# A change to a kernel

A Trainium2 kernel in raw Bass for eight cores. Each change is traced through the code before it is run; then its result is given, and at the end why.

## The inputs

The reference program's inputs, by name, type and shape, before any split over the cores:

~~~text
L0_attn_a_x: float32 [4, 2048, 256]
L0_attn_a_Wq: float32 [256, 256]
L0_attn_a_Wk: float32 [256, 256]
L0_attn_a_Wv: float32 [256, 256]
L0_attn_a_Wo: float32 [256, 256]
L0_attn_b_Wq: float32 [256, 256]
L0_attn_b_bq: float32 [256]
L0_attn_b_Wk: float32 [256, 256]
L0_attn_b_bk: float32 [256]
L0_attn_b_Wv: float32 [256, 256]
L0_attn_b_bv: float32 [256]
L0_ffn_W_r: float32 [256, 256]
L0_ffn_W_k: float32 [256, 256]
L0_ffn_W_v: float32 [256, 256]
L0_ffn_mu_r: float32 [256]
L0_ffn_mu_k: float32 [256]
~~~

## The kernel

This version passes the check below. Parts that the changes do not touch are left out, as marked.

~~~python
from collections import namedtuple
from contextlib import ExitStack
import concourse.bass as bass
from concourse import mybir
F32 = mybir.dt.float32
BF16 = mybir.dt.bfloat16
ALU = mybir.AluOpType
ACT = mybir.ActivationFunctionType
AX = mybir.AxisListType
P = 128
NCORES = 8
B, T, C = 4, 2048, 256
H, D = 16, 16
CH = C // P
BANK = 512
G = 4
HG = H // G
VW = 32
W = 64
# ... lines 20 to 22 left out
QW, SEG_TILES = 116, 5
QSEG = QW * SEG_TILES
L = 2 * QSEG
QT = 2 * SEG_TILES
QUARTER = T // 4
FAR_PART = T // 2 - QSEG
FAR_WIDTH, FAR_TILES = FAR_PART // 4, 4
FAR = 2 * FAR_PART
NK = FAR + L
# ... lines 32 to 39 stand in the diff
              Chunk(FAR, QW, 3), Chunk(FAR + 3 * QW, QW, 2), Chunk(FAR + QSEG, QW, 3), Chunk(FAR + QSEG + 3 * QW, QW, 2)]
EXTRA_CHUNKS = 3
Q_PART = [0, 0, 1, 1, 0, 2]
K_PART = [0, 1, 0, 1, 2, 0]
NPRODUCTS = len(Q_PART)
NPROD = NPRODUCTS * D
# ... lines 46 to 48 left out
FULL_ROWS = NPROD + NPOS + 3
BAND_ROWS = NPROD + 3
def product_rows(s):
    return slice(s, NPROD, len(Q_PART))
def size(chunk):
    return chunk.width * chunk.tiles
def wait_past(eng, semaphore, count):
    if count > 0:
        eng.wait_ge(semaphore, count)
def wait_last(eng, semaphores, n, each):
    for i, s in enumerate(semaphores):
        wait_past(eng, s, each * len(range(i, n, len(semaphores))))
def fill_values(eng, tiles):
# ... lines 62 to 68 stand in the diff
    for c, ch in enumerate(chunks):
        which = [w for w, of in enumerate((ch.start >= first_query, ch.start < end_key)) if of]
        kinds = [(w, m) for m in range(CH) for w in which]
        for i, (which, m) in enumerate(kinds):
            items.append(Item(len(items), c, which, m, i == 3))
    of_chunk = [[it for it in items if it.chunk == c] for c in range(len(chunks))]
    def on_pool(n):
        return sum(not it.on_vector for it in items[:n])
    def on_dve(n):
        return sum(it.on_vector for it in items[:n])
    seen, pairs = set(), []
    covered = set()
    for c, ch in enumerate(chunks):
# ... lines 82 to 88 left out
    def sb(name, shape, dt=F32):
        return memory.enter_context(nc.sbuf_tensor(f"{stage}_{name}", shape, dt))
    def sem(name):
        return ctx.enter_context(nc.semaphore(f"{stage}_{name}"))
    def psum(name, shape):
        return memory.enter_context(nc.psum_tensor(f"{stage}_{name}", shape, F32))
# ... lines 95 to 98 left out
    else:
        w_sb = [sb(f"w{n}_sb", [P, CH, C]) for n in "qkv"]
        qk_bias = sb("qk_bias", [P, 2, CH])
        v_bias = sb("v_bias", [P, C])
# ... lines 103 to 115 left out
    part_tiles = [sb("parts", [P, slots, 3, columns], BF16), *kept_parts]
    parts = [tile[:, i] for tile in part_tiles for i in range(tile.shape[1])]
    slots = len(parts)
# ... lines 119 to 140 left out
    pool_low_done = sem("pool_low_done")
    dve_low_done = sem("dve_low_done")
    v_ready = sem("v_ready")
    v_done = sem("v_done")
    parts_stored = [sem(f"parts_stored{i}") for i in range(slots)]
    def rows_of(c):
        ch = chunks[c]
        if x_tiles is None:
# ... lines 149 to 155 stand in the diff
        n = sum(it.chunk < chunks_stored for it in items) + more
        for slot in range(slots):
            wait_past(eng, parts_stored[slot], stored(slot, n))
# ... lines 159 to 167 stand in the diff
            "(j p) c -> p j c", p=ch.width)).then_inc(x_loaded[c % X_BUFFERS], 16)
    def sync(sp, loads_after):
        if x_tiles is None:
            load_x(sp, 0)
        if not loaded:
            for w, src in zip((w_sb[1], w_sb[0], w_sb[2]), (weights[1], weights[0], weights[2])):
                sp.dma_start(w[:], src.rearrange("(h p) d -> p h d", p=P)).then_inc(w_loaded, 16)
# ... lines 175 to 197 stand in the diff
        gp.wait_ge(aggr_done, c + 1)
        gp.tensor_tensor(vareps[tiles], meanvar[(*tiles, 1)], eps[0:ch.width, 0:ch.tiles], ALU.add
                         ).then_inc(vareps_done, 1)
# ... lines 201 to 203 left out
    def pool_first(gp, c):
# ... lines 205 to 209 left out
    def pool(gp):
        def take_high(it):
            cols = size(chunks[it.chunk])
            gp.wait_ge(high_done, it.n + 1)
            gp.tensor_tensor(rest[:, it.n % 4, 0:cols], full[:, it.n % 4, 0:cols],
                             parts[it.n % slots][:, 0, 0:cols], ALU.subtract).then_inc(pool_rest_done, 1)
        def take_mid(it):
            cols = size(chunks[it.chunk])
            gp.wait_ge(mid_done, it.n + 1)
            gp.tensor_tensor(parts[it.n % slots][:, 2, 0:cols], rest[:, it.n % 4, 0:cols],
                             parts[it.n % slots][:, 1, 0:cols], ALU.subtract).then_inc(pool_low_done, 1)
# ... lines 221 to 230 left out
        ch = chunks[c]
# ... lines 232 to 244 left out
        ch = chunks[c]
# ... lines 246 to 252 left out
    def vector_first(dve, c):
        if c == 0 and not loaded:
            dve.memset(qk_bias[:], 0.0)
            dve.memset(v_bias[:], 0.0).then_inc(bias_set, 1)
# ... lines 257 to 259 left out
    def vector(dve):
        for c, ch in enumerate(chunks):
            for it in of_chunk[c]:
                dve.wait_ge(qk_ready, it.n + 1)
                if it.n >= 4:
                    if items[it.n - 4].on_vector:
                        dve.wait_ge(dve_low_done, on_dve(it.n - 3))
                    else:
                        dve.wait_ge(pool_low_done, on_pool(it.n - 3))
                dve.tensor_scalar(full[:, it.n % 4, 0:size(ch)], pQK[:, it.n % 4, 0:size(ch)],
                                  qk_bias[:, it.which, it.half:it.half + 1], 0.25 if it.which == 0 else 1.0,
                                  ALU.add, ALU.mult).then_inc(full_done, 1)
# ... lines 272 to 274 left out
            for it in own:
                dve.wait_ge(high_done, it.n + 1)
                dve.tensor_tensor(rest[:, it.n % 4, 0:size(ch)], full[:, it.n % 4, 0:size(ch)],
                                  parts[it.n % slots][:, 0, 0:size(ch)], ALU.subtract).then_inc(dve_rest_done, 1)
            for r in pairs_of[c]:
# ... lines 280 to 284 left out
                op.then_inc(v_done, 1)
            if c + 2 < len(chunks):
                normal(dve, c + 2)
            for it in own:
                dve.wait_ge(mid_done, it.n + 1)
                dve.tensor_tensor(parts[it.n % slots][:, 2, 0:size(ch)], rest[:, it.n % 4, 0:size(ch)],
                                  parts[it.n % slots][:, 1, 0:size(ch)], ALU.subtract).then_inc(dve_low_done, 1)
    def scalar(act):
# ... lines 293 to 301 left out
        def high(it):
            cols = size(chunks[it.chunk])
            act.wait_ge(full_done, it.n + 1)
            wait_past(act, parts_stored[it.n % slots], stored(it.n % slots, it.n))
            act.activation(parts[it.n % slots][:, 0, 0:cols], full[:, it.n % 4, 0:cols], ACT.Copy
                           ).then_inc(high_done, 1)
        def mid(it):
            cols = size(chunks[it.chunk])
            if it.on_vector:
                act.wait_ge(dve_rest_done, on_dve(it.n) + 1)
            else:
                act.wait_ge(pool_rest_done, on_pool(it.n) + 1)
# ... lines 314 to 327 left out
    def tensor(pe):
        def transpose(c):
            ch = chunks[c]
            pe.wait_ge(xn_done, c + 1)
            wait_past(pe, xnT_done, 2 * c)
            for h in range(CH):
                for j in range(ch.tiles):
                    mm = pe.transpose(pT[:, h, j * ch.width:(j + 1) * ch.width],
                                      xn[0:ch.width, c % 2, j, h * P:(h + 1) * P], ident[0:ch.width, 0:ch.width])
                mm.then_inc(xT_ready, 1)
# ... lines 338 to 340 left out
        for c, ch in enumerate(chunks):
# ... lines 342 to 350 left out
            for r in pairs_of[c]:
                wait_past(pe, v_done, r - 1)
                for a, (_, part, row, rows) in enumerate(pairs[r][1]):
                    for h in range(CH):
                        mm = pe.matmul(pV[part:part + rows, r % 2, a], xnT[:, h, row:row + rows], w_sb[2][:, h],
                                       start=(h == 0), stop=(h == CH - 1))
                mm.then_inc(v_ready, 1)
    def wait_psum_read(pe):
        pe.wait_ge(xnT_done, 2 * len(chunks))
        pe.wait_ge(full_done, len(items))
        pe.wait_ge(v_done, len(pairs))
# ... lines 362 to 368 stand in the diff
KEY_TILES = [(i * FAR_WIDTH, FAR_WIDTH) for i in range(2 * FAR_TILES)] + [(FAR + i * QW, QW) for i in range(QT)]
FIRST_TILE = (2 * FAR_TILES, FAR_TILES, 0)
Unit = namedtuple("Unit", "turn chunk start width lo tile diagonal first last")
def units_of(n):
    s, _ = TURNS[n]
    out = []
    for c, (tile0, tiles) in enumerate(Q_CHUNKS):
# ... lines 376 to 387 left out
def pieces_of(n):
    s, _ = TURNS[n]
    out = []
    for i in range(SEG_TILES):
        first = KEY_TILES[FIRST_TILE[s]][0]
        end = FAR_PART if s == EXTRA else FAR + (s * SEG_TILES + i + 1) * QW
        parts = -(-(end - first) // BANK)
# ... lines 395 to 410 left out
        target, first = spent + rate * cost, done
# ... lines 412 to 419 left out
RING_BANKS = 3
LEAD_BANKS = RING_BANKS + 4
# ... lines 422 to 424 left out
    out, place = [], lead
    for at in range(steps):
# ... lines 427 to 432 left out
def split_rows(dve, bank, rows, cols, n, place, max_parts, max_rest, ring_ready, ring_read, max_loaded, split_step):
    flipped = bank[0:rows, 0:cols]
    dve.wait_ge(ring_ready, place + 1)
    wait_past(dve, max_loaded, 48 * n)
    dve.tensor_copy(max_parts[:, 0], flipped).then_inc(split_step, 1)
    dve.wait_ge(split_step, 4 * n + 1)
    dve.tensor_tensor(max_rest[:, 0], flipped, max_parts[:, 0], ALU.subtract).then_inc(ring_read, 1)
    dve.wait_ge(ring_read, place + 1)
    dve.tensor_copy(max_parts[:, 1], max_rest[:, 0]).then_inc(split_step, 1)
    dve.wait_ge(split_step, 4 * n + 2)
    dve.tensor_tensor(max_rest[:, 1], max_rest[:, 0], max_parts[:, 1], ALU.subtract).then_inc(split_step, 1)
    dve.wait_ge(split_step, 4 * n + 3)
    dve.tensor_copy(max_parts[:, 2], max_rest[:, 1]).then_inc(split_step, 1)
def normalise(dve, bank, place, n, inv, o_rows, tile0, tiles, g, ring_ready, inv_done, ring_read):
    sums = bank[0:QW, 0:tiles * P].rearrange("p (j h d) -> p j h d", j=tiles, h=HG)
    dve.wait_ge(ring_ready, place + 1)
    dve.reciprocal(inv[:, 0:tiles], sums[:, :, :, D:D + 1]).then_inc(inv_done, 1)
# ... lines 450 to 453 left out
def project_and_attend_full(nc, stage, consts, ident, identb, q_extra, k_extra, project_into, load_later, q_parts,
                            k_parts, v_sb, o_rows):
    with ExitStack() as ctx:
        def sb(name, shape, dt=F32):
            return ctx.enter_context(nc.sbuf_tensor(f"{stage}_{name}", shape, dt))
        def sem(name):
            return ctx.enter_context(nc.semaphore(f"{stage}_{name}"))
        def psum(name, shape):
            return ctx.enter_context(nc.psum_tensor(f"{stage}_{name}", shape, F32))
        ROWS = HG * SEG_TILES
# ... lines 464 to 480 left out
        max_parts = sb("max_parts", [ROWS, 3, QW], BF16)
# ... lines 482 to 484 left out
        with ExitStack() as memory:
            projection = project_into(nc, ctx, memory, None)
# ... lines 487 to 498 left out
        max_loaded = sem("max_loaded")
# ... lines 500 to 506 left out
        split_step = sem("split_step")
# ... lines 508 to 513 left out
        N_C, N_QK = 4, (1 + NPRODUCTS, 1 + 2 * NPRODUCTS)
# ... lines 515 to 517 left out
        def queries(s, h, first, width, rows=FULL_ROWS):
            seg = q_extra[0:rows, 0] if s == EXTRA else q_local[0:rows, s]
            return seg[:, h, first:first + width]
        def keys(h, first, width, rows=FULL_ROWS):
            return (k_extra[0:rows, h, first:first + width] if first < FAR_PART else
                    k_local[0:rows, h, first - FAR_PART:first - FAR_PART + width])
# ... lines 524 to 549 left out
        def split_maxima(eng, n, place):
            eng.wait_ge(ring_read, place + 1)
            wait_past(eng, max_loaded, 48 * n)
            done = SPLIT_STEPS * n
            eng.tensor_copy(max_parts[:, 0], flipped[:, n % 2]).then_inc(split_step, 1)
            eng.wait_ge(split_step, done + 1)
            eng.tensor_tensor(max_rest[:, 0], flipped[:, n % 2], max_parts[:, 0], ALU.subtract).then_inc(split_step, 1)
            eng.wait_ge(split_step, done + 2)
            eng.tensor_copy(max_parts[:, 1], max_rest[:, 0]).then_inc(split_step, 1)
            eng.wait_ge(split_step, done + 3)
            eng.tensor_tensor(max_rest[:, 1], max_rest[:, 0], max_parts[:, 1], ALU.subtract).then_inc(split_step, 1)
            eng.wait_ge(split_step, done + 4)
            eng.tensor_copy(max_parts[:, 2], max_rest[:, 1]).then_inc(split_step, 1)
        block = ctx.enter_context(nc.Block())
        @block.sync
        def _(sp):
            def load_products(dst, part, heads, signal):
                by_depth = part.rearrange("(m d a) t -> m d a t", m=CH, d=D)
                for m in range(CH):
                    lo, hi = max(heads[0], m * HALF_HEADS), min(heads[1], (m + 1) * HALF_HEADS)
                    if lo < hi:
                        sp.dma_start(dst[:, lo:hi], by_depth[m, :, lo - m * HALF_HEADS:hi - m * HALF_HEADS]
                                     ).then_inc(signal, 16)
            def load_keys(dst, first, end, heads, signal):
                lo, hi = heads
                sp.dma_start(dst[NPROD:FULL_ROWS, lo:hi], consts["k_fixed"][:, first:end].rearrange(
                    "r (a t) -> r a t", a=1).to_broadcast([NPOS + 3, hi - lo, end - first])).then_inc(signal, 16)
                for s in range(NPRODUCTS):
                    load_products(dst[product_rows(s)], k_parts[K_PART[s], :, first:end], heads, signal)
            def load_queries(dst, s, heads, signal):
                lo, hi = heads
                cols = slice(s * QSEG, (s + 1) * QSEG)
                sp.dma_start(dst[NPROD:NPROD + NPOS, lo:hi], consts["q_fixed"][lo:hi, :, cols].rearrange(
                    "h r t -> r h t")).then_inc(signal, 16)
                for s in range(NPRODUCTS):
                    load_products(dst[product_rows(s)], q_parts[Q_PART[s], :, cols], heads, signal)
            def fix_extra():
                sp.dma_start(k_extra[NPROD:FULL_ROWS], consts["k_fixed"][:, 0:FAR_PART].rearrange(
                    "r (a t) -> r a t", a=1).to_broadcast([NPOS + 3, H, FAR_PART])).then_inc(extra_fixed, 16)
                sp.dma_start(q_extra[NPROD:NPROD + NPOS, 0], consts["q_fixed"][:, :, EXTRA * QSEG:(EXTRA + 1) * QSEG
                    ].rearrange("h r t -> r h t")).then_inc(extra_fixed, 16)
            def load_masks():
                for dst, name in ((identb, "identb"), (mask_q, "mask_q"), (mask_k, "mask_k"), (unmerged, "unmerged")):
# ... lines 593 to 599 stand in the diff
                load_queries(q_local[:, 1], 1, HEADS[i], q_loaded[1][i])
            for i in range(2):
                load_queries(q_local[:, 0], 0, HEADS[i], q_loaded[0][i])
            sp.wait_ge(p_used, STARTS[G])
# ... lines 604 to 606 left out
        def _(pool):
            fill_values(pool, v_sb[:, FILL_SPLIT:]).then_inc(filled, 1)
# ... lines 609 to 613 left out
            def merge(k, i, place):
# ... lines 615 to 617 left out
                pool.wait_ge(weights_done, LOCAL_TURNS.index(unit.turn) + 1)
# ... lines 619 to 631 left out
            def store_max(n):
                s, g = TURNS[n]
                pool.wait_ge(split_step, SPLIT_STEPS * (n + 1))
                for part in range(3):
                    row = FULL_ROWS - 3 + part
                    at = slice(row, row + 1)
                    seg = q_extra[at, 0] if s == EXTRA else q_local[at, s]
                    pool.dma_start(seg[:, g * HG:(g + 1) * HG].rearrange("r h (t q) -> r (h t) q", q=QW),
                                   max_parts[:, part]).then_inc(max_loaded, 16)
# ... lines 641 to 650 left out
        def _(pe):
# ... lines 652 to 655 left out
            projection.wait_psum_read(pe)
            def wait_loaded(s, first_group):
                i = 0 if first_group else 1
                if s == EXTRA:
                    projection.wait_stored(pe, EXTRA_CHUNKS)
                    pe.wait_ge(extra_fixed, 32)
                else:
                    pe.wait_ge(k_loaded[i], 16 * N_QK[i])
                    pe.wait_ge(q_loaded[s][i], 16 * N_QK[i])
            def piece_into(bank, p):
                s, g = TURNS[p.turn]
                h, rows = g * HG + p.head, FULL_ROWS - 3
# ... lines 668 to 673 left out
            def flip_maxima(bank, n):
                pe.wait_ge(negmax_done, n + 1)
                pe.transpose(bank[0:ROWS, 0:QW], negmax[:, n], ident[0:QW, 0:QW]).then_inc(ring_ready, 1)
# ... lines 677 to 683 left out
            def use_ring(use):
                wait_past(pe, ring_read, max(lead, use.place - RING_BANKS + 1))
                bank = pM[:, use.place % RING_BANKS]
                if use.kind == "piece":
                    s, g = TURNS[use.what.turn]
                    if (s, g == 0) not in waited:
                        waited.add((s, g == 0))
# ... lines 691 to 709 left out
            def values(u):
                unit = UNITS[u]
                g, rows = TURNS[unit.turn].group, KEY_TILES[unit.tile][1]
                pe.wait_ge(p_ready, 2 * u + 2)
                if unit.first:
                    wait_past(pe, o_copied, sum(end < u for end in CHUNK_ENDS))
# ... lines 716 to 725 left out
            for at, uses in enumerate(uses_at):
                pieces = [use for use in uses if use.kind == "piece"]
                if at < len(UNITS):
# ... lines 729 to 732 left out
                    if at in STARTS:
                        pe.wait_ge(max_loaded, 48 * (UNITS[at].turn + 1))
# ... lines 735 to 746 left out
        def _(act):
            def copy_sums(end):
                width = UNITS[end].width
                act.wait_ge(p_used, end + 1)
# ... lines 751 to 755 left out
            for u, unit in enumerate(UNITS):
                rows = KEY_TILES[unit.tile][1]
# ... lines 758 to 762 left out
                for pair in range(2):
                    act.wait_ge(s_ready, 2 * u + pair + 1)
                    act.activation(probs[0:rows, u % 2, 2 * pair:2 * pair + 2, unit.lo:unit.width],
                                   pS[0:rows, pair, :, unit.lo:unit.width], ACT.Exp).then_inc(p_ready, 1)
# ... lines 767 to 770 left out
        def _(dve):
# ... lines 772 to 778 left out
            def compare_maxima(n):
# ... lines 780 to 782 left out
                dve.tensor_scalar(extra_max[:], negmax[:, g], unmerged[:, s:s + 1], None, ALU.add).then_inc(merge_step, 1)
# ... lines 784 to 789 left out
            def weigh(bank, place, i):
# ... lines 791 to 798 left out
                dve.wait_ge(weights_done, LOCAL_TURNS.index(unit.turn) + 1)
                wait_past(dve, merge_done, 4 * local_ends.index(i) - 2)
                dve.tensor_tensor(own_part[:, 0:tiles], sums, weight(i, 0), ALU.mult).then_inc(ring_read, 1)
                if i == local_ends[-1]:
# ... lines 803 to 807 left out
                    dve.reciprocal(inv[:, 0:tiles], merged[:, 0:tiles, :, D:D + 1]).then_inc(last_step, 1)
                    dve.wait_ge(last_step, 2)
                    dve.tensor_tensor(*divided(i), ALU.mult)
            def take_maxima(bank, n, place):
                dve.wait_ge(ring_ready, place + 1)
                wait_past(dve, split_step, SPLIT_STEPS * (n - 1))
# ... lines 814 to 816 left out
            fill_values(dve, v_sb[:, 0:FILL_SPLIT]).then_inc(filled, 1)
# ... lines 818 to 826 left out
            for at, uses in enumerate(uses_at):
# ... lines 828 to 835 left out
                for use in uses:
                    bank = pM[:, use.place % RING_BANKS]
                    if use.kind == "turn":
                        weigh(bank, use.place, use.what)
                        read = use.place + 1
                    elif use.kind == "flip":
                        take_maxima(bank, use.what, use.place)
                        read = use.place + 1
BT = -(-L // P)
LAST_Q = L - (BT - 1) * P
KPAD = W + L + W
# ... lines 847 to 857 stand in the diff
        def sem(name):
            return ctx.enter_context(nc.semaphore(f"{stage}_{name}"))
        def psum(name, shape):
# ... lines 861 to 874 stand in the diff
            last = mix_last_into(nc, ctx, ctx, memory)
        with ExitStack() as memory:
            feed_forward = mix_into(nc, ctx, memory, memory)
        q_op = sb("q_op", [BAND_ROWS, H, BT * P], BF16)
        k_op = sb("k_op", [BAND_ROWS, H, KPAD], BF16)
        pS = psum("pS", [P, 2, HG, 2 * P])
# ... lines 881 to 889 stand in the diff
        o_ready = sem("o_ready")
        ring_ready = sem("ring_ready")
        ring_read = sem("ring_read")
        negmax_done = sem("negmax_done")
# ... lines 894 to 900 stand in the diff
            i = i % LEAD_BANKS
            return pM[:, i] if i < RING_BANKS else pS_banks[i - RING_BANKS]
        finish = BT - 5
        lead_pieces = sorted(BAND_PIECES, key=lambda p: p[1])
        first_late = next(i for i, (_, t) in enumerate(lead_pieces) if (t + 2) * P + W > LAST_CHUNK)
        lead = len(lead_pieces) + 1
        steps = G * BT + 3
        pieces_at = {}
        for g in range(1, G):
            first, end = (g - 2) * BT + finish + 1 if g > 1 else 0, (g - 1) * BT + finish + 1
            cuts = [len(BAND_PIECES) * k // (end - first) for k in range(end - first + 1)]
            for k in range(end - first):
                pieces_at[first + k] = [(g, *p) for p in BAND_PIECES[cuts[k]:cuts[k + 1]]]
        turn_at = {g * BT + end + 3: [(g, v)] for g in range(G) for v, end in enumerate(BAND_ENDS)}
        uses_at = ring_uses(pieces_at, turn_at, {(g - 1) * BT + finish + 1: [g] for g in range(1, G)}, steps, lead)
        first_sums = (G - 1, 0)
        ring_end = uses_at[-1][-1].place + 1
        blocks = [(0, 4), (4, 4), (8, 2)]
        def q_rows(t):
# ... lines 920 to 962 stand in the diff
            def norm_first(c):
                if c > 0:
                    projection.pool_first(pool, c - 1)
            feed_forward.pool(pool, norm_first)
            projection.pool(pool)
            pool.memset(maxes[:], 0.0)
            pool.memset(k_op[:, :, 0:W], 0.0)
            pool.memset(k_op[:, :, W + L:], 0.0).then_inc(pads_set, 1)
            projection.wait_done(pool)
            last.pool(pool, lambda c: None)
        @block.tensor
        def _(pe):
            feed_forward.tensor(pe)
            feed_forward.wait_psum_read(pe)
            projection.tensor(pe)
            projection.wait_psum_read(pe)
            pe.wait_ge(pads_set, 1)
            def piece_into(bank, g, h, t):
                for a in range(2):
                    rows, cols = q_rows(t + a), k_cols(t + a)
                    mm = pe.matmul(bank[0:rows, 2 * P * a:2 * P * a + cols],
                                   q_op[0:NPROD, g * HG + h, (t + a) * P:(t + a) * P + rows],
                                   k_op[0:NPROD, g * HG + h, (t + a) * P:(t + a) * P + cols], start=True, stop=True)
                mm.then_inc(ring_ready, 1)
            def flip_maxima(bank, n):
                pe.wait_ge(negmax_done, n + 1)
                pe.transpose(bank[0:ROWS, 0:P], negmax[:], ident[:]).then_inc(ring_ready, 1)
            def turn_sums(bank, g, v):
                pe.wait_ge(o_copied, len(BAND_ENDS) * g + v + 1)
                tile0, tiles = blocks[v]
                for j in range(tiles):
# ... lines 994 to 1008 stand in the diff
                else:
                    flip_maxima(bank, use.what)
# ... lines 1011 to 1019 left out
            def values(g, t):
                tiles = range(t, min(t + 2, BT))
                pe.wait_ge(p_ready, g * BT + tiles[-1] + 1)
                if t - 1 in BAND_ENDS or t == 0:
                    wait_past(pe, o_copied, len(BAND_ENDS) * g + sum(end < t for end in BAND_ENDS))
                rows = q_rows(t)
                for j in tiles:
                    for h in range(HG):
                        lo = P * (t + 1 - j)
                        mm = pe.matmul(pO[VW * h:VW * (h + 1), t % 4 * P:t % 4 * P + rows], v_sb[:, j, g * HG + h],
                                       probs[:, (g * BT + j) % RING, h, lo:lo + rows],
# ... lines 1031 to 1040 stand in the diff
            flip_maxima(lead_bank(lead - 1), 0)
            for at, uses in enumerate(uses_at):
                g, j = divmod(at, BT)
# ... lines 1044 to 1048 left out
                if g < G:
                    if j == 0:
                        pe.wait_ge(max_loaded, 48 * (g + 1))
# ... lines 1052 to 1054 left out
                if 2 <= at < G * BT + 2:
# ... lines 1056 to 1058 left out
            pe.wait_ge(ring_read, ring_end)
            last.tensor(pe)
        @block.scalar
# ... lines 1062 to 1068 stand in the diff
                wait_past(act, o_ready, at - RING + 1)
                act.wait_ge(s_ready, at + 1)
                act.activation(probs[:, at % RING, :, lo:hi], pS[:, at % 2, :, lo:hi], ACT.Exp).then_inc(p_ready, 1)
            last.scalar(act)
        @block.vector
        def _(dve):
            def piece(bank, place, g, h, t):
                turn = place % LEAD_BANKS
                dve.wait_ge(ring_ready, place + 1)
# ... lines 1078 to 1084 stand in the diff
            def finish_maxima(g, place):
                dve.wait_ge(ring_read, place)
                dve.tensor_scalar(negmax[:], maxes[:, g % 2].rearrange("p h t -> p (h t)"), -1.0, None, ALU.mult
                                  ).then_inc(negmax_done, 1)
            def split_maxima(bank, n, place):
                split_rows(dve, bank, ROWS, P, n, place, max_parts, max_rest, ring_ready, ring_read, max_loaded,
                           split_step)
# ... lines 1092 to 1102 left out
            for at, uses in enumerate(uses_at):
# ... lines 1104 to 1107 left out
                if at >= 2:
                    g, t = divmod(at - 2, BT)
                    if g < G and t in BAND_ENDS:
                        first = t // 4 * 4 * P
                        cols = min(L, (t + 1) * P) - first
                        dve.wait_ge(o_ready, at - 1)
                        dve.tensor_copy(o_sb[:, g % 2, first:first + cols], pO[:, 0:cols]).then_inc(o_copied, 1)
# ... lines 1115 to 1134 left out
def mix(nc, ctx, early, memory, stage, ident, x_tiles, o_rows, wo_sb, wr_sb, wk_sb, wv_sb, mu, out_rows, v_next):
    chunks = LOCAL_CHUNKS
    NC = len(chunks)
    def sb(name, shape, of=memory):
        return of.enter_context(nc.sbuf_tensor(f"{stage}_{name}", shape, F32))
    def sem(name):
        return ctx.enter_context(nc.semaphore(f"{stage}_{name}"))
    def psum(name, shape):
        return memory.enter_context(nc.psum_tensor(f"{stage}_{name}", shape, F32))
# ... lines 1144 to 1192 left out
        first = chunks[c].start // QW
        return slice(first, first + chunks[c].tiles)
    pairs = [(c, n, ch.start // QW + 2 * n) for c, ch in enumerate(chunks) for n in range(ch.tiles // 2)]
    of_chunk = [[r for r, pair in enumerate(pairs) if pair[0] == c] for c in range(NC)]
    def pairs_before(c):
        return sum(len(rs) for rs in of_chunk[:c])
    def sync(sp):
        if out_rows is not None:
            for r, (c, n, tile) in enumerate(pairs):
                sp.wait_ge(x2_done, r + 1)
                sp.dma_start(out_rows[tile * QW:(tile + 2) * QW].rearrange("(j p) c -> p j c", p=QW),
                             x_tiles[0:QW, tile:tile + 2]).then_inc(x_stored, 16)
            sp.wait_ge(x_stored, 16 * len(pairs))
    def pool(pool, after):
# ... lines 1207 to 1215 left out
        def differ(c):
            first, cols = chunks[c].start, size(chunks[c])
# ... lines 1218 to 1251 left out
        at = tiles_of(c)
# ... lines 1253 to 1263 left out
        at = tiles_of(c)
# ... lines 1265 to 1269 left out
    def vector(dve, after, begun):
        def blend(c):
            first, cols = chunks[c].start, size(chunks[c])
# ... lines 1273 to 1310 left out
    def scalar(act):
        def copy_oT(c):
            if wo_sb is None:
                return
            cols = size(chunks[c])
# ... lines 1316 to 1321 left out
        def copy_xnT(c):
            first, cols = chunks[c].start, size(chunks[c])
# ... lines 1324 to 1330 left out
        for c in range(NC):
            cols = size(chunks[c])
# ... lines 1333 to 1340 left out
            for h in range(CH):
                act.wait_ge(relu_done, 2 * c + h + 1)
                act.activation(act_k[:, h, 0:cols], relu[:, h, 0:cols], ACT.Square).then_inc(act_k_done, 1)
# ... lines 1344 to 1350 left out
    def tensor(pe):
# ... lines 1352 to 1375 left out
        def transpose(c):
            pe.wait_ge(xn_done, c + 1)
            wait_past(pe, xnT_done, 2 * c)
            for h in range(CH):
                for j in range(chunks[c].tiles):
                    mm = pe.transpose(pT[:, h, j * QW:(j + 1) * QW], xn[:, c % 2, j, h * P:(h + 1) * P],
                                      ident[0:QW, 0:QW])
                mm.then_inc(xT_ready, 1)
# ... lines 1384 to 1387 left out
        for c in range(NC):
            cols = size(chunks[c])
# ... lines 1390 to 1412 left out
    def wait_rows(eng, c):
        eng.wait_ge(x2_done, pairs_before(c + 1))
    def wait_psum_read(pe):
        pe.wait_ge(xnT_done, 2 * NC)
        pe.wait_ge(gate_done, len(pairs))
        pe.wait_ge(prod_done, len(pairs))
    return Mix(sync, pool, residual, normal, vector, scalar, tensor, wait_rows, wait_psum_read)
def build(nc, ins, consts, out):
    def scratch(name, shape, dt=F32):
        return nc.dram_tensor(name, shape, dt, kind="Internal").ap()
    q_parts = scratch("q_parts", [3, C, L + QSEG], BF16)
    k_parts = scratch("k_parts", [3, C, NK], BF16)
    x = ins["L0_attn_a_x"]
    v_full = [(k, 0, start, rows) for k, (start, rows) in enumerate(KEY_TILES)]
    with ExitStack() as ctx:
        def sb(name, shape, dt=F32, of=ctx):
            return of.enter_context(nc.sbuf_tensor(name, shape, dt))
        ident = sb("ident", [P, P])
        identb = sb("identb", [P, P], BF16)
        widest_chunk = max(size(ch) for ch in ALL_CHUNKS)
        with ExitStack() as extra:
            q_extra = sb("q_extra", [FULL_ROWS, 1, H, QSEG], BF16, extra)
            k_extra = sb("k_extra", [FULL_ROWS, H, FAR_PART], BF16, extra)
            parts_first = sb("parts_first", [P, 3, 3, widest_chunk], BF16, extra)
        o_rows = sb("o_rows", [QW, QT, C])
        x_mid = sb("x_mid", [QW, QT, C])
        names = ("L0_attn_a_Wo", "L0_ffn_W_r", "L0_ffn_W_k", "L0_ffn_W_v", "L0_attn_b_Wq", "L0_attn_b_Wk", "L0_attn_b_Wv")
        wo_sb, wr_sb, wk_sb, wv_sb, *wb_sb = w_sb = [sb(f"{n}_sb", [P, CH, C]) for n in names]
        mu = sb("mu", [P, 2, CH])
        qk_bias = sb("qk_bias", [P, 2, CH])
        v_bias = sb("v_bias", [P, C])
        mask_q = sb("mask_q", [P, 3, 2, 2 * P])
        mask_k = sb("mask_k", [P, 3, 2 * P], BF16)
# ... lines 1446 to 1452 stand in the diff
            sp.dma_start(x_mid[:], x[FAR:NK].rearrange("(j p) c -> p j c", p=QW)).then_inc(loaded, 16)
            for w, name in zip(w_sb, names):
                sp.dma_start(w[:], ins[name].rearrange("(h p) d -> p h d", p=P)).then_inc(loaded, 16)
            with nc.allow_non_contiguous_dma(reason="256 factors or biases, one a partition"):
                for dst, name in columns:
                    sp.dma_start(dst, ins[name].rearrange("(h p) -> p h", p=P)).then_inc(loaded, 16)
            sp.dma_start(v_bias[:], ins["L0_attn_b_bv"].rearrange("(a c) -> a c", a=1).to_broadcast([P, C])
                         ).then_inc(loaded, 16)
            sp.dma_start(mask_q[:], consts["band_q"]).then_inc(loaded, 16)
            sp.dma_start(mask_k[:], consts["band_k"]).then_inc(loaded, 16)
            return 1 + len(w_sb) + len(columns) + 3
        def mix_first(*memory):
# ... lines 1465 to 1473 stand in the diff
            project_and_attend_full(nc, "full", consts, ident, identb, q_extra, k_extra, project_all, load_later,
# ... lines 1475 to 1481 stand in the diff
    starts = (half - QSEG, half) if inner else (0, T - QSEG)
    if inner:
        far = [np.arange(FAR_PART), np.arange(FAR_PART)]
    else:
        far = [np.arange(half, half + FAR_PART), np.arange(QSEG, half)]
    local = [np.arange(s, s + QSEG) for s in starts]
    extra = 0 if inner else 1
    return np.concatenate([*far, *local, local[extra]]), extra
def constants(core):
    import numpy as np
    bf16 = mybir.dt.np(BF16)
    def three_parts(a):
        parts = []
# ... lines 1495 to 1501 left out
    position, extra = tokens_of(core)
# ... lines 1503 to 1515 left out
    def masked(valid):
# ... lines 1517 to 1537 left out
def kernel(**inputs):
    import numpy as _np
    import concourse.bacc as _bacc
    from concourse import mybir as _mybir
    from concourse.bass_utils import run_bass_kernel_spmd as _run
    nc = _bacc.Bacc("TRN2", target_bir_lowering=False, num_devices=1)
    def given(name, a):
# ... lines 1545 to 1553 stand in the diff
    for core in range(NCORES):
        arrays = {f"in_{n}": a for n, a in shared.items()}
        arrays["in_L0_attn_a_x"] = _np.ascontiguousarray(x[core // 2][positions[core]])
        arrays.update({f"const_{n}": _np.ascontiguousarray(a) for n, a in constants(core).items()})
        per_core.append(arrays)
    ins = {n: given(f"in_{n}", per_core[0][f"in_{n}"]) for n in [*shared, "L0_attn_a_x"]}
    consts = {n[6:]: given(n, a) for n, a in per_core[0].items() if n.startswith("const_")}
    out = nc.dram_tensor("out_x", (L, C), F32, kind="ExternalOutput").ap()
# ... lines 1562 to 1564 left out
    for core in range(NCORES):
# ... lines 1566 to 1569 left out
~~~

## The check

Each version is built for the chip and then run in the instruction-level simulator with its race detector on. The run must end, and the outputs must be finite and agree with the reference within bounds. A version can fail by a data race, a semaphore race, a deadlock, NaN or inf, wrong values, a read of memory that it has not written, or a refusal by the build. The simulator fills memory that was never written with NaN and refuses most reads of bytes that still belong to an earlier tile.

## Change 1, to the kernel above

~~~diff
--- before.py
+++ after.py
@@ -32,8 +32,8 @@
 NT = NK + QSEG
 EXTRA = 2
 Chunk = namedtuple("Chunk", "start width tiles")
-Projection = namedtuple("Projection", "sync pool_first pool vector_first vector scalar tensor wait_stored wait_psum_read wait_done")
-Extra = namedtuple("Extra", "queries keys")
+Projection = namedtuple("Projection", "sync pool_first pool vector_first vector scalar tensor wait_stored wait_psum_read wait_done wait_direct wait_values")
+Direct = namedtuple("Direct", "chunks queries keys")
 HALF_HEADS = P // D
 LOCAL_CHUNKS = [Chunk(0, QW, 2), Chunk(2 * QW, QW, 4), Chunk(6 * QW, QW, 4)]
 ALL_CHUNKS = [Chunk(NK, QW, 3), Chunk(NK + 3 * QW, QW, 2), Chunk(0, FAR_WIDTH, 4), Chunk(FAR_PART, FAR_WIDTH, 4),
@@ -62,7 +62,7 @@
     eng.memset(tiles[:, :, :, D:D + 1], 1.0)
     return eng.memset(tiles[:, :, :, D + 1:VW], 0.0)
 def project(nc, ctx, memory, wait_rows, stage, ident, x_rows, x_tiles, weights, loaded, chunks, first_query, end_key, slots,
-            q_parts, k_parts, v_sb, v_tiles, kept_parts=(), extra=None):
+            q_parts, k_parts, v_sb, v_tiles, kept_parts=(), direct=None, order=None):
     n_rows = max(ch.start + size(ch) for ch in chunks)
     Item = namedtuple("Item", "n chunk which half on_vector")
     items = []
@@ -149,7 +149,7 @@
             return xt[0:ch.width, c % X_BUFFERS, 0:ch.tiles]
         return x_tiles[0:ch.width, ch.start // QW:ch.start // QW + ch.tiles]
     def goes_direct(it):
-        return extra is not None and it.chunk < EXTRA_CHUNKS
+        return direct is not None and it.chunk < direct.chunks
     def stored(slot, n):
         return sum(16 * (NPRODUCTS if goes_direct(it) else 1) for it in items[slot:n:slots])
     def wait_stored(eng, chunks_stored, more=0):
@@ -159,9 +159,13 @@
     def operand(it):
         ch, heads = chunks[it.chunk], slice(it.half * HALF_HEADS, (it.half + 1) * HALF_HEADS)
         if it.which == 0:
-            first = ch.start - NK
-            return Q_PART, extra.queries[:, 0, heads, first:first + size(ch)]
-        return K_PART, extra.keys[:, heads, ch.start:ch.start + size(ch)]
+            return Q_PART, direct.queries(heads, ch.start, size(ch))
+        return K_PART, direct.keys(heads, ch.start, size(ch))
+    def wait_direct(eng, ns):
+        for n in ns:
+            eng.wait_ge(parts_stored[n % slots], stored(n % slots, n + 1))
+    def wait_values(eng):
+        eng.wait_ge(v_done, len(pairs))
     def load_x(eng, c):
         ch = chunks[c]
         eng.dma_start(rows_of(c), x_rows[ch.start:ch.start + size(ch)].rearrange(
@@ -175,23 +179,23 @@
         if x_tiles is None:
             for c in range(1, X_BUFFERS):
                 load_x(sp, c)
-        for c, ch in enumerate(chunks):
-            for i, it in enumerate(of_chunk[c], -len(of_chunk[c])):
-                if it.on_vector:
-                    sp.wait_ge(dve_low_done, on_dve(it.n) + 1)
-                else:
-                    sp.wait_ge(pool_low_done, on_pool(it.n) + 1)
-                if goes_direct(it):
-                    part_of, dst = operand(it)
-                    for s in range(NPRODUCTS):
-                        sp.dma_start(dst[product_rows(s)], parts[it.n % slots][:, part_of[s], 0:size(ch)]
-                                     ).then_inc(parts_stored[it.n % slots], 16)
-                else:
-                    dst, at = (q_parts, ch.start - first_query) if it.which == 0 else (k_parts, ch.start)
-                    sp.dma_start(dst[:, it.half * P:(it.half + 1) * P, at:at + size(ch)].rearrange("s p t -> p s t"),
-                                 parts[it.n % slots][:, :, 0:size(ch)]).then_inc(parts_stored[it.n % slots], 16)
-                if (c, i) in loads_after:
-                    loads_after[c, i]()
+        for it in items if order is None else [items[n] for n in order]:
+            c, ch = it.chunk, chunks[it.chunk]
+            if it.on_vector:
+                sp.wait_ge(dve_low_done, on_dve(it.n) + 1)
+            else:
+                sp.wait_ge(pool_low_done, on_pool(it.n) + 1)
+            if goes_direct(it):
+                part_of, dst = operand(it)
+                for s in range(NPRODUCTS):
+                    sp.dma_start(dst[product_rows(s)], parts[it.n % slots][:, part_of[s], 0:size(ch)]
+                                 ).then_inc(parts_stored[it.n % slots], 16)
+            else:
+                dst, at = (q_parts, ch.start - first_query) if it.which == 0 else (k_parts, ch.start)
+                sp.dma_start(dst[:, it.half * P:(it.half + 1) * P, at:at + size(ch)].rearrange("s p t -> p s t"),
+                             parts[it.n % slots][:, :, 0:size(ch)]).then_inc(parts_stored[it.n % slots], 16)
+            if it.n in loads_after:
+                loads_after[it.n]()
     def norm(gp, c):
         ch = chunks[c]
         tiles = (slice(0, ch.width), c % 2, slice(0, ch.tiles))
@@ -362,7 +366,8 @@
     def wait_done(eng):
         wait_stored(eng, len(chunks))
         eng.wait_ge(v_done, len(pairs))
-    return Projection(sync, pool_first, pool, vector_first, vector, scalar, tensor, wait_stored, wait_psum_read, wait_done)
+    return Projection(sync, pool_first, pool, vector_first, vector, scalar, tensor, wait_stored, wait_psum_read, wait_done,
+                      wait_direct, wait_values)
 Turn = namedtuple("Turn", "segment group")
 TURNS = [Turn(s, g) for s in (EXTRA, 1, 0) for g in range(G)]
 LOCAL_TURNS = [n for n, turn in enumerate(TURNS) if turn.segment != EXTRA]
@@ -593,7 +598,7 @@
                     sp.dma_start(dst[:], consts[name]).then_inc(c_loaded, 16)
                 fix_extra()
             sp.dma_start(ident[:], consts["ident"]).then_inc(ident_loaded, 16)
-            projection.sync(sp, {(0, -1): load_masks})
+            projection.sync(sp, {3: load_masks})
             projection.wait_done(sp)
             for i in range(2):
                 load_keys(k_local, FAR_PART, NK, HEADS[i], k_loaded[i])
@@ -847,11 +852,13 @@
 V_BAND = [(0, W, 0, W)] + [(j, 0, j * P - W, min(P, L - j * P + W)) for j in range(1, BT)]
 BAND_PIECES = [(h, t) for t in range(0, BT, 2) for h in range(HG)]
 BAND_ENDS = [3, 7, BT - 1]
+PROJECT_ORDER = [0, 1, 4, 5, 2, 8, 9, 3, 6, 7, 10, 11]
+ITEMS_OF_HALF = [[0, 1, 4, 5, 8, 9], [2, 3, 6, 7, 10, 11]]
 RING = 4
 def band_edge(t):
     return 0 if t == 0 else 2 if t >= BT - 2 else 1
 def mix_attend_band_and_mix(nc, stage, consts, ident, identb, mask_q, mask_k, mix_into, project_into, mix_last_into,
-                            q_parts, k_parts, v_sb, o_rows):
+                            v_sb, o_rows):
     with ExitStack() as ctx:
         def sb(name, shape, dt=F32):
             return ctx.enter_context(nc.sbuf_tensor(f"{stage}_{name}", shape, dt))
@@ -861,14 +868,16 @@
             return ctx.enter_context(nc.psum_tensor(f"{stage}_{name}", shape, F32))
         ROWS = HG * BT
         held = sb("held", [P, LEAD_BANKS])
-        masked = sb("masked", [P, LEAD_BANKS, 2, 2 * P], BF16)
         maxes = sb("maxes", [P, 2, HG, BT])
         negmax = sb("negmax", [P, ROWS])
         max_rest = sb("max_rest", [ROWS, 2, P])
         max_parts = sb("max_parts", [ROWS, 3, P], BF16)
         inv = sb("inv", [QW, SEG_TILES, HG, 1])
+        kept = [sb("parts_apart", [P, 4, 3, size(LOCAL_CHUNKS[-1])], BF16)]
+        operands = (lambda heads, first, cols: q_op[:, heads, first:first + cols],
+                    lambda heads, first, cols: k_op[:, heads, W + first:W + first + cols])
         with ExitStack() as memory:
-            projection = project_into(nc, ctx, memory, lambda eng, c: feed_forward.wait_rows(eng, c))
+            projection = project_into(nc, ctx, memory, lambda eng, c: feed_forward.wait_rows(eng, c), kept, operands)
         probs = sb("probs", [P, RING, HG, 2 * P])
         o_sb = sb("o_sb", [P, 2, L])
         with ExitStack() as memory:
@@ -881,9 +890,7 @@
         pM = psum("pM", [P, RING_BANKS, BANK])
         pO = psum("pO", [P, BANK])
         pads_set = sem("pads_set")
-        first_loaded = sem("first_loaded")
         ones_loaded = sem("ones_loaded")
-        qk_loaded = [sem(f"qk_loaded{g}") for g in range(G)]
         max_loaded = sem("max_loaded")
         s_ready = sem("s_ready")
         p_ready = sem("p_ready")
@@ -894,7 +901,6 @@
         split_step = sem("split_step")
         o_copied = sem("o_copied")
         inv_done = sem("inv_done")
-        N_QK = 12
         LAST_CHUNK = LOCAL_CHUNKS[-1].start
         pS_banks = [pS[:, i // 2, i % 2 * 2:i % 2 * 2 + 2].rearrange("p a c -> p (a c)") for i in range(4)]
         def lead_bank(i):
@@ -920,43 +926,22 @@
             return LAST_Q if t == BT - 1 else P
         def k_cols(t):
             return min(2 * P, KPAD - t * P)
+        def store_max(eng, g):
+            eng.wait_ge(split_step, 4 * g + 4)
+            for s in range(3):
+                row = BAND_ROWS - 3 + s
+                eng.dma_start(q_op[row:row + 1, g * HG:(g + 1) * HG].rearrange("r h (t q) -> r (h t) q", q=P),
+                              max_parts[:, s]).then_inc(max_loaded, 16)
         block = ctx.enter_context(nc.Block())
         @block.sync
         def _(sp):
-            def load_qk(g, first, end, signal, products=range(6)):
-                heads = slice(g * HG, (g + 1) * HG)
-                channels = slice(g * HG * D, (g + 1) * HG * D)
-                for s in products:
-                    rows = product_rows(s)
-                    sp.dma_start(q_op[rows, heads, first:end], q_parts[Q_PART[s], channels, first:end].rearrange(
-                        "(h d) t -> d h t", d=D)).then_inc(signal, 16)
-                    sp.dma_start(k_op[rows, heads, W + first:W + end], k_parts[K_PART[s], channels, first:end].rearrange(
-                        "(h d) t -> d h t", d=D)).then_inc(signal, 16)
             feed_forward.sync(sp)
             feed_forward.wait_rows(sp, len(LOCAL_CHUNKS) - 1)
             sp.dma_start(k_op[NPROD:BAND_ROWS, :, W:W + L], consts["k_fixed"][NPOS:NPOS + 3, 0:L].rearrange(
                 "r (a t) -> r a t", a=1).to_broadcast([3, H, L])).then_inc(ones_loaded, 16)
-            last_chunk = len(LOCAL_CHUNKS) - 1
-            def load_first(products):
-                projection.wait_stored(sp, last_chunk)
-                load_qk(0, 0, LAST_CHUNK, first_loaded, products)
-            projection.sync(sp, {(last_chunk - 1, -1): lambda: load_first(range(0, 3)),
-                                 (last_chunk, -3): lambda: load_first(range(3, 6))})
-            projection.wait_stored(sp, last_chunk, 2)
-            load_qk(0, LAST_CHUNK, L, qk_loaded[0])
-            load_qk(1, 0, L, qk_loaded[1])
-            projection.wait_stored(sp, len(LOCAL_CHUNKS))
-            def store_max(g):
-                sp.wait_ge(split_step, 4 * g + 4)
-                for s in range(3):
-                    row = BAND_ROWS - 3 + s
-                    sp.dma_start(q_op[row:row + 1, g * HG:(g + 1) * HG].rearrange("r h (t q) -> r (h t) q", q=P),
-                                 max_parts[:, s]).then_inc(max_loaded, 16)
-            store_max(0)
-            for g in range(2, G):
-                load_qk(g, 0, L, qk_loaded[g])
+            projection.sync(sp, {})
             for g in range(1, G):
-                store_max(g)
+                store_max(sp, g)
             last.sync(sp)
         @block.gpsimd
         def _(pool):
@@ -994,15 +979,15 @@
                     q = (tile0 + j) * QW
                     mm = pe.transpose(bank[0:QW, j * P:(j + 1) * P], o_sb[:, g % 2, q:q + QW], ident[:])
                 mm.then_inc(ring_ready, 1)
-            groups_here = {0}
+            halves_here = {0}
             def use_ring(use):
                 wait_past(pe, ring_read, max(lead, use.place - RING_BANKS + 1))
                 bank = pM[:, use.place % RING_BANKS]
                 if use.kind == "piece":
-                    g = use.what[0]
-                    if g not in groups_here:
-                        groups_here.add(g)
-                        pe.wait_ge(qk_loaded[g], 16 * N_QK)
+                    m = use.what[0] * HG // HALF_HEADS
+                    if m not in halves_here:
+                        halves_here.add(m)
+                        projection.wait_direct(pe, ITEMS_OF_HALF[m])
                     piece_into(bank, *use.what)
                 elif use.kind == "turn":
                     turn_sums(bank, *use.what)
@@ -1031,10 +1016,10 @@
                                        start=(j == t), stop=(j == tiles[-1]))
                 mm.then_inc(o_ready, 1)
             pe.wait_ge(ones_loaded, 16)
-            pe.wait_ge(first_loaded, 16 * N_QK)
+            projection.wait_direct(pe, ITEMS_OF_HALF[0][:-2])
             for at, p in enumerate(lead_pieces):
                 if at == first_late:
-                    pe.wait_ge(qk_loaded[0], 16 * N_QK)
+                    projection.wait_direct(pe, ITEMS_OF_HALF[0][-2:])
                 wait_past(pe, ring_read, at - LEAD_BANKS + 1)
                 piece_into(lead_bank(at), 0, *p)
             wait_past(pe, ring_read, lead - LEAD_BANKS)
@@ -1062,7 +1047,8 @@
         def _(act):
             feed_forward.scalar(act)
             projection.scalar(act)
-            projection.wait_done(act)
+            projection.wait_values(act)
+            store_max(act, 0)
             for at in range(G * BT):
                 j = at % BT
                 lo, hi = (P if j == 0 else 0), (P + LAST_Q if j == BT - 1 else 2 * P)
@@ -1078,7 +1064,7 @@
                 dve.memset(held[:, turn:turn + 1], 0.0)
                 for a in range(2):
                     rows, cols = q_rows(t + a), k_cols(t + a)
-                    op = dve.tensor_tensor_reduce(masked[0:rows, turn, a, 0:cols], bank[0:rows, 2 * P * a:2 * P * a + cols],
+                    op = dve.tensor_tensor_reduce(bank[0:rows, 2 * P * a:2 * P * a + cols], bank[0:rows, 2 * P * a:2 * P * a + cols],
                                                   mask_q[0:rows, band_edge(t), a, 0:cols], 1.0, LOWEST,
                                                   ALU.add, ALU.max, accum_out=maxes[0:rows, g % 2, h, t + a:t + a + 1])
                 op.then_inc(ring_read, 1)
@@ -1446,7 +1432,10 @@
         def project_all(*memory):
             return project(*memory, "proj_a", ident, x, None, [ins[f"L0_attn_a_W{n}"] for n in "qkv"], False,
                            ALL_CHUNKS, FAR, NK, 8, q_parts, k_parts, v_far, v_full,
-                           [parts_first, parts_apart], Extra(q_extra, k_extra))
+                           [parts_first, parts_apart], Direct(
+                               EXTRA_CHUNKS,
+                               lambda heads, first, cols: q_extra[:, 0, heads, first - NK:first - NK + cols],
+                               lambda heads, first, cols: k_extra[:, heads, first:first + cols]))
         def load_later(sp, loaded):
             columns = [(mu[:, 0], "L0_ffn_mu_k"), (mu[:, 1], "L0_ffn_mu_r"), (qk_bias[:, 0], "L0_attn_b_bq"),
                        (qk_bias[:, 1], "L0_attn_b_bk")]
@@ -1465,9 +1454,10 @@
             return mix(*memory, "mix_a", ident, x_mid, o_rows, wo_sb, wr_sb, wk_sb, wv_sb, mu, None, v_band)
         def mix_last(*memory):
             return mix(*memory, "mix_b", ident, x_mid, o_rows, None, wr_sb, wk_sb, wv_sb, mu, out, None)
-        def project_local(*memory):
-            return project(*memory, "proj_b", ident, None, x_mid, [*wb_sb, qk_bias, v_bias], True, LOCAL_CHUNKS, 0, L, 4,
-                           q_parts, k_parts, v_band, V_BAND)
+        def project_local(nc, ctx, memory, wait_rows, kept, operands):
+            return project(nc, ctx, memory, wait_rows, "proj_b", ident, None, x_mid, [*wb_sb, qk_bias, v_bias], True,
+                           LOCAL_CHUNKS, 0, L, 5, None, None, v_band, V_BAND, kept,
+                           Direct(len(LOCAL_CHUNKS), *operands), PROJECT_ORDER)
         with ExitStack() as values:
             parts_apart = sb("parts_apart", [P, 4, 3, widest_chunk], BF16, values)
             v_far = sb("v_far", [P, len(KEY_TILES), H, VW], F32, values)
@@ -1475,7 +1465,7 @@
                                     q_parts, k_parts, v_far, o_rows)
         v_band = sb("v_band", [P, BT, H, VW])
         mix_attend_band_and_mix(nc, "band", consts, ident, identb, mask_q, mask_k, mix_first, project_local, mix_last,
-                                q_parts, k_parts, v_band, o_rows)
+                                v_band, o_rows)
 def tokens_of(core):
     import numpy as np
     half, inner = T // 2, core % 2
@@ -1545,9 +1535,9 @@
         return nc.dram_tensor(name, a.shape, _mybir.dt.from_np(a.dtype), kind="ExternalInput").ap()
     shared = {n: _np.ascontiguousarray(_np.asarray(a).T if n in _TRANSPOSED else _np.asarray(a))
               for n, a in inputs.items()}
-    for n in ("L0_attn_a_Wq", "L0_attn_a_Wk"):
-        halves = shared[n].reshape(C, CH, HALF_HEADS, D)
-        shared[n] = _np.ascontiguousarray(halves.transpose(0, 1, 3, 2).reshape(C, C))
+    for n in ("L0_attn_a_Wq", "L0_attn_a_Wk", "L0_attn_b_Wq", "L0_attn_b_Wk", "L0_attn_b_bq", "L0_attn_b_bk"):
+        halves = shared[n].reshape(-1, CH, HALF_HEADS, D)
+        shared[n] = _np.ascontiguousarray(halves.transpose(0, 1, 3, 2).reshape(shared[n].shape))
     x = shared.pop("L0_attn_a_x")
     positions = [tokens_of(core)[0] for core in range(NCORES)]
     per_core = []
~~~

### Trace

Step 1. The diff, hunk by hunk.
- Tuples: `Projection` gains `wait_direct` and `wait_values`; `Extra` becomes `Direct` with a chunk count.
- `project`: takes `direct` and `order`; `operand` uses callables.
- `sync` of the projection: a flat loop over items, in `order` if given; `loads_after` is keyed by item number.
- Full stage: `load_masks` is keyed by 3.
- Band: `masked` removed, `kept` (4 slots) added, q_op and k_op filled straight from `parts`; `first_loaded` and `qk_loaded` removed.
- `store_max(0)` moves to the scalar queue; that engine waits only on `v_done`.
- The reduction writes PSUM in place.
- Host: columns of the b weights and biases are permuted.

Step 2. Items of `proj_b`. Each of the three chunks gives (0,0), (1,0), (0,1), (1,1), so items are 4c..4c+3, and 3, 7, 11 are on Vector. Half 0 is 0,1,4,5,8,9 and half 1 is 2,3,6,7,10,11, which matches `ITEMS_OF_HALF`. `PROJECT_ORDER` names each of 0..11 once.

Step 3. Slots. `slots = len(parts)` is 5 + 4 = 9. Items 0 and 9 share slot 0, 1 and 10 slot 1, 2 and 11 slot 2. `high(9)` waits for `parts_stored[0]` at 96, `high(10)` slot 1 at 96, `high(11)` slot 2 at 96. The sync queue issues 0,1,4,5,2 before it waits for item 8. Items 3..8 meet empty slots, so nothing on the way to item 5 or 8 needs a later store. Could item 11 block 9? No: 2 is issued before 8. No cycle.

Step 4. Can a `wait_direct` be met by the wrong increments? For item 0 the value is 6*16 = 96; item 9's increments follow `high(9)`, which itself waited for 96. Item 9 needs 192. Items 10 and 11 need 192 on slots 1 and 2, item 2 needs 96. Each value is a full total of the DMAs issued so far, which is what the Trainium skill's DMA page asks for, since only the full count means landed.

Step 5. Layout. The source is [128, cols] in channel order depth-major (d, head); the destination `q_op[s:96:6, heads, cols]` is [16, 8, cols]. Weights reshape to (256,2,8,16) and swap to (256,2,16,8). Biases reshape to (1,2,8,16), swap and return to (256,). `qk_bias` is loaded as "(h p) -> p h", so it follows the same channel order. The value weights are untouched. Keys land at W + first, as before.

Step 6. PE waits. The lead waits on 0,1,4,5, columns 0..695. `first_late` needs (t+2)*128+64 > 696, so t = 4; at t = 2 the reach is 576. Then 8 and 9 are awaited. For g = 1, m = 4//8 = 0, already awaited. For g = 2, m = 1, and all of half 1 is awaited before its pieces. Scores of a group follow its pieces on the same queue. Rows 96..98 of k_op still wait for `ones_loaded`, the pads for `pads_set`.

Step 7. `max_loaded`. Group 0's 48 come from the scalar queue, later ones from sync. Sync's `store_max(1)` waits for `split_step` 8, and `split_rows` for n = 1 first waits for `max_loaded` 48. The first wait cannot be met by a mixture. Scalar waits for split step 4, which needs the lead pieces, hence stores up to item 9; it blocks none of those. Product DMAs touch rows 0..95, these rows 96..98.

Step 8. In-place reduction. Output and first input are fp32 in one bank, and `mask_q` is in SBUF: one PSUM tensor input, a 4-byte write, both allowed by the Trainium skill's PSUM page. `ring_read` rises at completion of the second op, and PE refills the bank only after it. Nothing reads the raw scores again.

Step 9. `load_masks`. The old key (0,-1): chunk 0 of `ALL_CHUNKS` starts at NK, so only queries, items 0 and 1; the key was item 1. The new key 3 is chunk 1's last item. The load moves later; the printed `wait_ge(extra_fixed, 32)` on PE still covers the part in `fix_extra`, and item 3 needs none of those loads.

Step 10. The removed `wait_done(act)`. `probs` (4*4*256*4 = 16384 B) and `o_sb` (9280 B) reuse projection memory. Compute readers: PE waits for `pads_set`, raised after `projection.pool`, and Vector reaches the lead after its own projection, so compute uses are ordered before the first Exp. DMA reads are not: items 3, 10, 11 sit in slots 3, 1, 2 of the scoped `parts`, and their stores may still run when Exp 0 writes, since half 1 is awaited only at g = 2, step 6. Items 6 and 7 are in `kept`.

Step 11. Does `parts` lie under `probs` or `o_sb`? It is allocated after lines 103 to 115, left out. Sizes suggested by the uses: `xn` 8192, `full` 7424, `rest` 7424, `xnT` 9280, together 32320 B against 25664 B. If these precede `parts`, it starts beyond `o_sb`. The printed lines do not settle this; it remains the main risk.

Step 12. q_op is now written from item 0's store on. Does it overlap projection memory? The old `load_first` wrote the start of q_op while the last chunk was in work, so the old projection ended below it. `parts` grows by 2784 B; the gap depends on early tiles of `last`, left out. Mix memory is retired by `wait_rows(sp, ...)` ahead of the first store.

Step 13. Space. Persistent 64800 + band scalars and `kept` 13516 + 25664 + q_op and k_op 82176 = 186156 B, before `last`'s early tiles. The net lasting growth is 11136 - 7168 = 3968 B. The full total cannot be formed. Closures over q_op and k_op are evaluated when the block is traced, after both exist; call arguments match the signature.

Step 14. Weighing. Order, counts, layout and the PSUM operand all close. The riskiest new access is the Exp write into `probs` beside stores from slots 1 to 3, closed only by the likely place of `parts` beyond 25664 B. No fault is established on the printed lines; a pass is expected, with a data race as the alternative.

Verdict before the run: it passes the check (chance of passing: 69 in 100).

### Result

The version passed the check.

## Why change 1 passed

A near version failed with a data race:

~~~text
RaceCondition: Single-core race (core 0)
WRITE(band_masked) without proper synchronization with prior op WRITE(band_masked) which is DVE instruction #789, but this WRITE is only synchronized with DVE instructions through #786.
Prior Instruction I-8455 : DVE TENSOR_TENSOR_REDUCE_ADD_MAX out=[dt.bfloat16@band_masked_set:[[1024, 128], [1, 256]], dt.float32@band_maxes_set:[[80, 128], [1, 1]]] in=[dt.float32@band_pM_set:[[1536, 128], [1, 256]], dt.float32@mask_q_set:[[1536, 128], [1, 256]], -300000000000000000000000000000000000000, 1] isa_opcode=174 verify=True op_name=TENSOR_TENSOR_REDUCE_ADD_MAX rd1_en=True subdim=0 shape=CustomDveShape.TTSS imm2=0.0 row=1 perf_max=0 stateful=False 
[cut]
~~~

From that version to this one:

~~~diff
--- before.py
+++ after.py
@@ -869,5 +869,4 @@
         ROWS = HG * BT
         held = sb("held", [P, LEAD_BANKS])
-        masked = sb("masked", [P, 2, 2, 2 * P], BF16)
         maxes = sb("maxes", [P, 2, HG, BT])
         negmax = sb("negmax", [P, ROWS])
@@ -1066,5 +1065,5 @@
                 for a in range(2):
                     rows, cols = q_rows(t + a), k_cols(t + a)
-                    op = dve.tensor_tensor_reduce(masked[0:rows, place % 2, a, 0:cols], bank[0:rows, 2 * P * a:2 * P * a + cols],
+                    op = dve.tensor_tensor_reduce(bank[0:rows, 2 * P * a:2 * P * a + cols], bank[0:rows, 2 * P * a:2 * P * a + cols],
                                                   mask_q[0:rows, band_edge(t), a, 0:cols], 1.0, LOWEST,
                                                   ALU.add, ALU.max, accum_out=maxes[0:rows, g % 2, h, t + a:t + a + 1])
~~~

Could the reduction's output be rewritten before an earlier reduction finished? The near version wrote `masked[0:rows, place % 2, a, 0:cols]`, so place n reused the slot of place n − 2. PE's waits before `ring_ready` give less: in the lead `wait_past(pe, ring_read, at - LEAD_BANKS + 1)` covers place n − 7, later `use.place - RING_BANKS + 1` covers n − 3. The message matches: the write of `band_masked` meets DVE #789 while synchronised only through #786. The message supplies the rule: queue order on Vector alone does not order two writes.

In this version the output is `bank[0:rows, 2 * P * a:2 * P * a + cols]`. A bank is reused at distance 7 in the lead and 3 in the ring, exactly what those waits cover. The second reduction raises `ring_read`, PE then refills the bank, `mm.then_inc(ring_ready, 1)` follows, and `dve.wait_ge(ring_ready, place + 1)` carries the order back. The original `masked`, indexed by `turn` over seven slots, had the same protection, since 7 is at least either distance.

The operands are legal by the Trainium skill's PSUM page: an fp32 write and one tensor input from PSUM, with `mask_q` in SBUF.

The trace in hindsight. The forecast was right. Step 8 decided it: "PE refills the bank only after it" names the chain that orders the output, though it does not count reuse distances 7 and 3. The sums recount: 32320, 25664, 186156 and 3968 B, and 696 against 576 and 832. Steps 10 to 12 rested on left-out allocation lines, step 11 by a guess at tile order. The pass shows that the checker found no conflict between the late stores and `probs`, and that the space sufficed; it does not show which placement did so, and it settles nothing about a chip.

To carry over. When a Vector output moves or gets fewer slots, compare its reuse distance with the distance that the semaphore waits cover; writing in place into a PSUM bank inherits the bank's own handshake, if operand rules hold.
